# A change to a kernel

A Trainium2 kernel in raw Bass. Each change is traced through the code before it is run; then its result is given, and at the end why.

## The inputs

The reference program's inputs, by name, type and shape:

~~~text
L0_attn_hidden_states: float32 [2, 1024, 256]
L0_attn_Wx: float32 [128, 256]
L0_attn_bx: float32 [128]
L0_attn_Wz: float32 [512, 256]
L0_attn_bz: float32 [512]
L0_attn_conv_w: float32 [512, 1, 4]
L0_attn_conv_b: float32 [512]
L0_attn_WB: float32 [128, 256]
L0_attn_WC: float32 [512, 256]
L0_attn_Wdt_down: float32 [128, 256]
L0_attn_Wdt: float32 [512, 128]
L0_attn_bdt: float32 [512]
L0_attn_A_log: float32 [512, 16]
L0_attn_D: float32 [512]
L0_attn_Wout: float32 [256, 512]
L0_attn_bout: float32 [256]
L0_ffn_gate_kernel: float32 [256, 8]
L0_ffn_w0_kernel: float32 [8, 256, 512]
L0_ffn_w1_kernel: float32 [8, 256, 512]
L0_ffn_wo_kernel: float32 [8, 512, 256]
L0_c: float32 [2, 256]
L0_wmod: float32 [256, 1536]
~~~

## The kernel

This version passes the check below. Parts that the changes do not touch are left out, as marked.

~~~python
from contextlib import ExitStack
import numpy as np
import concourse.bass as bass
from concourse import mybir
F32 = mybir.dt.float32
BF16 = mybir.dt.bfloat16
U32 = mybir.dt.uint32
I32 = mybir.dt.int32
ALU = mybir.AluOpType
ACT = mybir.ActivationFunctionType
AX = mybir.AxisListType
P = 128
NB = 2
L = 1024
DM = 256
DIN = 512
DXB = 128
DS = 16
DC = 4
NE = 8
MLP = 512
T = NB * L
NT = T // P
NTB = L // P
KD = DM // P
CH = DIN // P
HF = 512
BLK = P // DS
GRP = 64
NBK = GRP // BLK
NG = NB * DIN // GRP
# ... lines 32 to 42 stand in the diff
        def sb(name, shape, dt=F32):
            return ctx.enter_context(nc.sbuf_tensor(name, shape, dt))
        def sem(name):
            return ctx.enter_context(nc.semaphore(name))
        xs_dram = nc.dram_tensor("expert_in_scratch", (NS * P, DM), F32, kind="Internal").ap()
        ys_dram = nc.dram_tensor("expert_out_scratch", (NS * P, DM), F32, kind="Internal").ap()
# ... lines 49 to 51 left out
        PS = ctx.enter_context(nc.psum_tensor("PS", [P, 8, HF], F32))
        x_tok = sb("x_tok", [P, NT, DM])
        hT = sb("hT", [P, KD, T])
        uT = sb("uT", [P, NB * CH, L])
        col = sb("col", [P, NCOL])
        bdt2 = sb("bdt2", [P, CH])
# ... lines 58 to 67 stand in the diff
        row = sb("row", [P, DM])
        gate_sb = sb("gate_sb", [P, KD, NE])
        wz_sb = sb("wz_sb", [P, KD, DIN])
        wout_sb = sb("wout_sb", [P, CH, DM])
        w12 = sb("w12", [P, 4, NT])
        posu = sb("posu", [P, 2, NT], U32)
        etab = sb("etab", [P, NS], I32)
        nhalf = sb("nhalf", [P, NT])
        stat = sb("stat", [P, NT, 6])
        mv = sb("mv", [P, NT, 2])
        rstd = sb("rstd", [P, NT])
# ... lines 79 to 81 left out
        def carve(area, size):
            at = [0]
            def take(n, dt=F32):
                words = n if dt is not BF16 else n // 2
                a = area[:, at[0]:at[0] + words]
                at[0] += words
                assert at[0] <= size, at[0]
                return a if dt is F32 else a.bitcast(dt)
            return take
        take = carve(Y, NB * CH * L)
        xn = take(2 * 4 * DM).rearrange("p (r t n) -> p r t n", r=2, t=4)
# ... lines 93 to 100 left out
        take = carve(pool, POOL)
# ... lines 102 to 115 left out
        take = carve(pool, POOL)
# ... lines 117 to 125 left out
        take = carve(pool, POOL)
        w0_sb = take(NE * KD * MLP).rearrange("p (e k n) -> p e k n", e=NE, k=KD)
        w1_sb = take(NE * KD * MLP).rearrange("p (e k n) -> p e k n", e=NE, k=KD)
        v_st = take(2 * DIN).rearrange("p (r k n) -> p r k n", r=2, k=CH)
        x2n = take(2 * DM).rearrange("p (r n) -> p r n", r=2)
        x2m = take(2 * DM).rearrange("p (r n) -> p r n", r=2)
# ... lines 132 to 140 stand in the diff
        tri = take(P, BF16)
        ones = take(P, BF16)
        tots = take(NT * NE).rearrange("p (t n) -> p t n", t=NT)
        pre = take((NT + 1) * NE).rearrange("p (t n) -> p t n", t=NT + 1)
        cnt = take(NE)
        cnti = take(NE, I32)
        off = take(NE + 1)
# ... lines 148 to 151 left out
        ef = take(NS)
        h2row = hT[:, :, :].rearrange("p k n -> p (k n)").rearrange("p (t n) -> p t n", t=NT)
        wo_sb = Y[:, :].rearrange("p (e k n) -> p e k n", e=NE, k=KM)
        take = carve(uT[:, :, :].rearrange("p c n -> p (c n)"), NB * CH * L)
# ... lines 156 to 160 left out
        yo = take(2 * DM).rearrange("p (r n) -> p r n", r=2)
        back_rows = pool[:, 0:2 * NT * DM].rearrange("p (r t n) -> p r t n", r=2, t=NT)
        x_in, small_in, w_in, sels_in = sem("x_in"), sem("small_in"), sem("w_in"), sem("sels_in")
        silu_c, c_wide, mod_mm, mod_step = sem("silu_c"), sem("c_wide"), sem("mod_mm"), sem("mod_step")
        col_done, zero_done, nhalf_done = sem("col_done"), sem("zero_done"), sem("nhalf_done")
        stat_done, aggr_done, rstd_done = sem("stat_done"), sem("aggr_done"), sem("rstd_done")
        xn_done, turned, h_done = sem("xn_done"), sem("turned"), sem("h_done")
        six_mm, six_copied, x_mm, dt_mm = (sem(n) for n in ("six_mm", "six_copied", "x_mm", "dt_mm"))
        xpad_done, u_done, conv_step = sem("xpad_done"), sem("u_done"), sem("conv_step")
        sp_abs, sp_exp, sp_w, sp_ln, sp_k, sp_sub, sp_min = (
            sem(n) for n in ("sp_abs", "sp_exp", "sp_w", "sp_ln", "sp_k", "sp_sub", "sp_min"))
        dt_free, delta_done, du_done = sem("dt_free"), sem("delta_done"), sem("du_done")
        hi_done, r1_done, mid_done, lo_done = (sem(n) for n in ("hi_done", "r1_done", "mid_done", "lo_done"))
        parts_out = [sem(f"parts_out{r}") for r in range(4)]
        B_out, C_out = sem("B_out"), [sem("C_out0"), sem("C_out1")]
        a_over, b_over, c_over, passed = sem("a_over"), sem("b_over"), sem("c_over"), sem("passed")
        sel_done, stk_free = sem("sel_done"), sem("stk_free")
        stk_in, brep_in = [sem("stk_in0"), sem("stk_in1")], [sem("brep_in0"), sem("brep_in1")]
        crep_in = [sem(f"crep_in{h}") for h in range(4)]
# ... lines 180 to 202 stand in the diff
        @block.sync
        def _(sp):
            sp.dma_start(x_tok[:, :, :], x_dram).then_inc(x_in, 16)
            sp.dma_start(cT_sb, cT.rearrange("(k p) n -> p k n", p=P)).then_inc(small_in, 16)
# ... lines 207 to 213 stand in the diff
            for dst, src in ((wdd_sb, wdd), (wx_sb, wx), (wB_sb, wB), (wC_sb, wC), (wz_sb[:, :, :], wz),
                             (wout_sb[:, :, :], wout), (gate_sb[:, :, :], gate)):
                sp.dma_start(dst, src.rearrange("(k p) n -> p k n", p=P)).then_inc(w_in, 16)
# ... lines 217 to 224 stand in the diff
            for r in range(2):
                sp.sem_inc(C_out[r], 16)
            sp.sem_inc(B_out, 16)
            with sp.Fori(0, NB) as b:
                def C_to_dram(c):
                    sp.wait_ge(six_copied, b * SIX + (2 + c + 2))
                    sp.dma_start(C_dram[bass.ds(b * DIN + c * P, P), :], C_st[:, c % 2, :]).then_inc(C_out[c % 2], 16)
                sp.wait_ge(six_copied, b * SIX + 3)
                sp.dma_start(B_dram[bass.ds(b * DXB, P), :], B_st).then_inc(B_out, 16)
# ... lines 234 to 249 left out
            sp.sem_inc(stk_free, 2)
            sp.sem_inc(ysum_done, 2 * NBK)
# ... lines 252 to 269 left out
            for dst, src in ((w0_sb, w0), (w1_sb, w1)):
                for e in range(NE):
                    sp.dma_start(dst[:, e], src[e].rearrange("(k p) n -> p k n", p=P)).then_inc(w01_in, 16)
            sp.wait_ge(c_over, 4)
            for e in range(NE):
                sp.dma_start(wo_sb[:, e], wo[e].rearrange("(k p) n -> p k n", p=P)).then_inc(wo_in, 16)
# ... lines 276 to 298 stand in the diff
            pe.wait_ge(c_wide, KD * NB)
            for j in range(6 * KD):
                for k in range(KD):
                    m = pe.matmul(PS[:, 0, NB * j:NB * j + NB], wmod_sb[:, k, P * j:P * j + P], sc[:, k, :],
# ... lines 303 to 310 left out
            pe.sem_inc(h_done, 4)
# ... lines 312 to 321 left out
            pe.sem_inc(six_copied, 1)
            pe.sem_inc(dt_free, 1)
            pe.sem_inc(xpad_done, 2)
            with pe.Fori(0, NB) as b:
                def project(bank, k_chunks, w, rhs, done):
# ... lines 327 to 329 left out
                    m.then_inc(done, 1)
# ... lines 331 to 361 left out
            pe.sem_inc(sz_done, 2)
# ... lines 363 to 370 left out
            pe.sem_inc(scan_done, 2)
            pe.sem_inc(dbu_done, 2)
            pe.sem_inc(exp_done, 1)
            pe.sem_inc(yev_done, 1)
            def front(g2, r, k):
# ... lines 376 to 389 left out
                if k == NBK - 1:
                    pe.wait_ge(dl_mm, n)
                    pe.sem_inc(stk_free, 1)
# ... lines 393 to 411 left out
            for r in range(2):
                for k in range(NBK):
                    if k + LAG < NBK:
                        front(NG // 2 - 1, r, k + LAG)
                    elif r == 0:
                        front(NG // 2 - 1, 1, k + LAG - NBK)
# ... lines 418 to 438 stand in the diff
            pe.matmul(PS[:, 7, 0:NT * NE], ones, ohs, start=True, stop=True).then_inc(count_mm, 1)
            pe.drain().then_inc(c_over, 1)
            def turn(s2, r):
                pe.wait_ge(xg_in[r], s2 * 16 + 16)
                pe.wait_ge(xT_done, s2 * 2 + (r + 1))
                for k in range(KD):
                    m = pe.transpose(PS[:, 0, P * k:P * k + P], xg[:, r, P * k:P * k + P], ident[:, :])
                m.then_inc(xT_mm, 1)
            def expert_of(s2, r):
                return pe.value_load(etab[0:1, bass.ds(s2 * 2 + r, 1)], min_val=0, max_val=NE - 1)
            def hidden(s2, r):
# ... lines 450 to 460 stand in the diff
                for k in range(KM):
                    m = pe.transpose(PS[:, 1, P * k:P * k + P], inter[:, r, P * k:P * k + P], ident[:, :])
                m.then_inc(iT_mm, 1)
            def outward(s2, r):
                e = expert_of(s2, r)
                pe.wait_ge(iT_done, s2 * 2 + (r + 2))
                pe.wait_ge(yo_done, s2 * 2 + (r + 1))
                for k in range(KM):
                    m = pe.matmul(PS[:, 6 + r, 0:DM], intT[:, r, k, :],
                                  wo_sb[:, bass.ds(e, 1), k, :].rearrange("p e n -> p (e n)"), start=k == 0, stop=k == KM - 1)
                m.then_inc(oe_mm, 1)
            pe.wait_ge(c_over, 4)
            pe.wait_ge(w01_in, 16 * 2 * NE)
            pe.wait_ge(wo_in, 16 * NE)
            pe.sem_inc(xT_done, 1)
            pe.sem_inc(inter_done, 2)
            pe.sem_inc(iT_done, 1)
            pe.sem_inc(yo_done, 2)
# ... lines 479 to 496 stand in the diff
            act.activation(sc, cT_sb, ACT.Silu).then_inc(silu_c, 1)
            for b in range(NB):
                act.activation(negA[:, b, :], col[:, AL:NCOL], ACT.Exp).then_inc(col_done, 1)
            act.wait_ge(mod_step, 3)
            with act.Fori(0, NB) as b:
                for j in range(2):
                    act.wait_ge(turned, b * 2 + (j + 1 + 2))
                    for k in range(KD):
                        act.activation(hT[:, k, bass.ds(b * L + j * HF, HF)], PS[:, 4 + 2 * j + k, :], ACT.Identity,
                                       bias=modc[:, k, bass.ds(b, 1)], scale=modc[:, KD + k, bass.ds(b, 1)]).then_inc(h_done, 1)
            act.wait_ge(zero_done, 2)
            with act.Fori(0, NB) as b:
                def copy_six(use, dst):
                    act.wait_ge(six_mm, b * SIX + (use + 1))
                    act.activation(dst, pair(6), ACT.Copy).then_inc(six_copied, 1)
# ... lines 512 to 521 left out
                def exp_abs(c):
# ... lines 523 to 526 left out
                    act.activation(spa[:, c % 2, :], spa[:, c % 2, :], ACT.Exp, scale=-1.0).then_inc(sp_exp, 1)
# ... lines 528 to 533 left out
                def hi(i):
# ... lines 535 to 542 left out
                    act.activation(parts[:, i % 4, 0, :], src, ACT.Copy).then_inc(hi_done, 1)
                def mid(i):
                    act.wait_ge(r1_done, b * ITEMS + (i + 1 + 3))
                    act.activation(parts[:, i % 4, 1, :], r1[:, i % 2, :], ACT.Copy).then_inc(mid_done, 1)
# ... lines 547 to 596 left out
            act.activation(sel[0:96], sels_f[0:96], ACT.Copy).then_inc(sel_done, 1)
            act.sem_inc(prod_done, 2)
            decay = negA[:, :, :].rearrange("p b n -> p (b n)")
            with act.Fori(0, NG // 2) as g2:
                for n in range(2 * NBK):
                    act.wait_ge(dl_mm, g2 * (2 * NBK) + (n + 1))
                    act.wait_ge(scan_done, g2 * (2 * NBK) + (n + 1))
                    act.activation(da[:, n % 2, :], pair(0), ACT.Exp,
# ... lines 605 to 613 stand in the diff
            act.drain().then_inc(c_over, 1)
            def take_rows(s2, r):
                act.wait_ge(xT_mm, s2 * 2 + (r + 1))
                act.wait_ge(h01_mm, s2 * 2 + (r + 1))
# ... lines 618 to 630 stand in the diff
                act.sem_inc(yo_out[r], 16)
# ... lines 632 to 646 stand in the diff
            dve.wait_ge(silu_c, 1)
            for k in range(KD):
                for b in range(NB):
                    dve.tensor_scalar(sc_wide[:, k, b, :], ident[:, :], 0.0, sc[:, k, b:b + 1], ALU.mult, ALU.add).then_inc(c_wide, 1)
            dve.memset(zrow[:, :], 0.0).then_inc(zero_rows, 1)
# ... lines 652 to 654 left out
            dve.tensor_scalar(bdt2[:, :], col[:, BDT:BDT + CH], 2.0, None, ALU.mult).then_inc(zero_done, 1)
            dve.wait_ge(col_done, NB)
            dve.tensor_scalar(negA[:, :, :], negA[:, :, :], -1.0, None, ALU.mult).then_inc(col_done, 1)
            dve.wait_ge(x_in, 16)
            with dve.Fori(0, NT) as t:
                dve.bn_stats(stat[:, bass.ds(t, 1), :], x_tok[:, bass.ds(t, 1), :]).then_inc(stat_done, 1)
            dve.wait_ge(stat_done, NT)
            for t in range(NT):
                dve.bn_aggr(mv[:, t, :], stat[:, t, :]).then_inc(aggr_done, 1)
            dve.wait_ge(mod_mm, 1)
            dve.tensor_copy(modc[:, :, :], PS[:, 0, 0:6 * KD * NB].rearrange("p (j b) -> p j b", b=NB)).then_inc(mod_step, 1)
            dve.wait_ge(mod_step, 1)
            for n, j in ((1, KD), (2, 4 * KD)):
                dve.tensor_scalar(modc[:, j:j + KD, :], modc[:, j:j + KD, :], 1.0, None, ALU.add).then_inc(mod_step, 1)
            dve.tensor_copy(grow[:, :, :, :].rearrange("p b i n -> p (b i n)"),
                            PS[:, 1:5, :].rearrange("p a n -> p (a n)")).then_inc(mod_step, 1)
            dve.wait_ge(mod_step, 4)
            gates = grow[:, :, 0:2, :].rearrange("p b i n -> p b (i n)")
            dve.tensor_scalar(grow[:, :, 2, :], grow[:, :, 2, :], 1.0, None, ALU.add).then_inc(mod_step, 1)
            dve.tensor_scalar(gate_tmp[:, 0], gates, 0.0, 2.0, ALU.is_ge, ALU.mult).then_inc(mod_step, 1)
            dve.scalar_tensor_tensor(gate_tmp[:, 1], gates, -1.0, gates, ALU.mult, ALU.max).then_inc(mod_step, 1)
# ... lines 676 to 678 left out
            dve.scalar_tensor_tensor(gates, gate_tmp[:, 0], -1.0, gate_tmp[:, 1], ALU.add, ALU.mult).then_inc(mod_step, 1)
            dve.wait_ge(rstd_done, 2)
            dve.sem_inc(turned, 2)
            with dve.Fori(0, NB) as b:
                for j in range(2):
                    dve.wait_ge(turned, b * 2 + (j + 1))
                    for t in range(4):
                        at = b * NTB + (4 * j + t)
                        dve.tensor_scalar(xn[:, j, t:t + 1, :], x_tok[:, bass.ds(at, 1), :], mv[:, bass.ds(at, 1), 0],
                                          rstd[:, bass.ds(at, 1)], ALU.subtract, ALU.mult).then_inc(xn_done, 1)
            dve.sem_inc(u_done, 2)
            dve.sem_inc(r1_done, 3)
            dve.sem_inc(lo_done, 2)
            with dve.Fori(0, NB) as b:
                def conv(c):
                    dve.wait_ge(xpad_done, b * CH + (c + 3))
                    dve.wait_ge(u_done, b * CH + (c + 1))
                    for k in range(DC):
                        tap = col[:, CW + DC * c + k:CW + DC * c + k + 1]
                        if k == 0:
                            dve.tensor_scalar(acc[:, c % 2, :], xpad[:, c % 2, k:k + L], tap, None, ALU.mult).then_inc(conv_step, 1)
                        else:
                            dve.wait_ge(conv_step, b * (CH * DC) + (c * DC + k))
                            dve.scalar_tensor_tensor(acc[:, c % 2, :], xpad[:, c % 2, k:k + L], tap, acc[:, c % 2, :],
                                                     ALU.mult, ALU.add).then_inc(conv_step, 1)
# ... lines 704 to 717 left out
                def rest(i):
# ... lines 719 to 721 left out
                    dve.tensor_tensor(r1[:, i % 2, :], src[:, i // 2 % 2, :], parts[:, i % 4, 0, :],
                                      ALU.subtract).then_inc(r1_done, 1)
# ... lines 724 to 747 left out
            def drive(g2, r, k):
# ... lines 749 to 753 left out
                dve.tensor_tensor(dbu[:, k % 2, :], pair(2 + 2 * (k % 2)), brep[:, r, :], ALU.mult).then_inc(dbu_done, 1)
            def scan(g2, r, k):
# ... lines 756 to 759 left out
                dve.tensor_tensor_scan(hst[:, k % 2, :], da[:, k % 2, :], dbu[:, k % 2, :], 0.0,
                                       ALU.mult, ALU.add).then_inc(scan_done, 1)
            def leave(g2):
                dve.wait_ge(ysum_done, g2 * (2 * NBK) + 4 * NBK)
                chunk = uT[:, bass.ds(g2, 1), :].rearrange("p c n -> p (c n)")
                dve.scalar_tensor_tensor(chunk, chunk, Dcol[:, bass.ds(g2, 1)], pair(6), ALU.mult, ALU.add).then_inc(yev_done, 1)
# ... lines 766 to 775 left out
            with dve.Fori(1, NG // 2) as g2:
                chunk_of_blocks(g2, False)
            leave(NG // 2 - 1)
            dve.drain().then_inc(b_over, 1)
# ... lines 780 to 844 stand in the diff
            settled()
            step(dve.tensor_tensor(ohs, oh[:, 0].rearrange("p t n -> p (t n)"), oh[:, 1].rearrange("p t n -> p (t n)"), ALU.add))
            assert route[0] == ROUTE["picked"]
            dve.wait_ge(count_mm, 1)
# ... lines 849 to 858 left out
            step(dve.tensor_copy(cnt, cnti))
            step(dve.memset(off[:, 0:1], 0.0))
            for e in range(NE - 1):
                settled()
# ... lines 863 to 873 stand in the diff
            settled()
            for i in range(2):
                step(dve.tensor_tensor(ohp[:, i], oh[:, i], place, ALU.mult))
            settled()
# ... lines 878 to 882 left out
            dve.sem_inc(placed, 1)
            dve.wait_ge(ex_done, 1)
            step(dve.tensor_scalar(w12[:, 2, :], w12[:, 1, :], 1.0, None, ALU.add))
            settled()
            step(dve.reciprocal(w12[:, 2, :], w12[:, 2, :]))
            settled()
            step(dve.tensor_tensor(w12[:, 3, :], w12[:, 1, :], w12[:, 2, :], ALU.mult))
            settled()
# ... lines 891 to 896 stand in the diff
                dve.wait_ge(iT_mm, s2 * 2 + (r + 3))
                dve.wait_ge(oe_mm, s2 * 2 + (r + 1))
                dve.tensor_copy(intT[:, r].rearrange("p k n -> p (k n)"), PS[:, 1, :]).then_inc(iT_done, 1)
            dve.wait_ge(c_over, 4)
# ... lines 901 to 928 stand in the diff
            gp.wait_ge(nhalf_done, 1)
            gp.wait_ge(aggr_done, NT)
            gp.tensor_scalar(rstd[:, :], mv[:, :, 1], EPS, None, ALU.add).then_inc(rstd_done, 1)
            gp.wait_ge(rstd_done, 1)
            gp.tensor_tensor(rstd[:, :], rstd[:, :], nhalf[:, :], ALU.pow).then_inc(rstd_done, 1)
            with gp.Fori(0, NB) as b:
                def corrected(c):
                    gp.wait_ge(sp_k, b * CH + (c + 1))
                    gp.tensor_tensor(spl[:, c % 2, :], spl[:, c % 2, :], spw[:, c % 2, :], ALU.subtract).then_inc(sp_sub, 1)
                def times_u(c):
                    gp.wait_ge(delta_done, b * CH + (c + 1))
                    gp.wait_ge(u_done, b * CH + (c + 3))
                    gp.tensor_tensor(spa[:, c % 2, :], delta[:, c % 2, :],
                                     uT[:, bass.ds(b * CH + c, 1), :].rearrange("p c n -> p (c n)"), ALU.mult).then_inc(du_done, 1)
                def low(i):
                    gp.wait_ge(mid_done, b * ITEMS + (i + 1))
                    gp.tensor_tensor(parts[:, i % 4, 2, :], r1[:, i % 2, :], parts[:, i % 4, 1, :], ALU.subtract).then_inc(lo_done, 1)
# ... lines 946 to 954 left out
            with gp.Fori(0, NG) as g:
                for k in range(NBK):
                    gp.wait_ge(scan_done, g * NBK + (k + 3))
                    if k % 2 == 0:
                        gp.wait_ge(crep_in[k // 2], g * 16 + 16)
                    gp.wait_ge(ysum_done, g * NBK + (k + 1 + 2 * NBK - 4))
# ... lines 961 to 1006 stand in the diff
    from concourse import mybir as _mybir
    from concourse.bass_utils import run_bass_kernel_spmd as _run
    a = {k[3:]: _np.asarray(v) for k, v in inputs.items()}
    at = {k.replace("attn_", ""): v for k, v in a.items()}
# ... lines 1011 to 1016 left out
    cols = _np.concatenate([by_channel(repeated(at["bx"])), by_channel(at["conv_b"]), by_channel(at["bdt"]),
                            by_channel(at["D"]), by_channel(at["bz"]), by_channel(at["conv_w"].reshape(DIN, DC)),
                            at["A_log"].reshape(DIN // BLK, BLK, DS).transpose(2, 1, 0).reshape(P, -1)], axis=1)
    rows = _np.broadcast_to(at["bout"][None], (P, DM))
# ... lines 1021 to 1027 stand in the diff
    m = _np.arange(P)
    for part in range(PARTS):
        for j in range(4):
            sels[32 * part + BLK * j + m % BLK, j, m] = 1
# ... lines 1032 to 1047 left out
~~~

## The check

Each version is built for the chip and then run in the instruction-level simulator with its race detector on. The run must end, and the outputs must be finite and agree with the reference within bounds. A version can fail by a data race, a semaphore race, a deadlock, NaN or inf, wrong values, a read of memory that it has not written, or a refusal by the build. The simulator fills memory that was never written with NaN and refuses most reads of bytes that still belong to an earlier tile. The race detector takes semaphore waits and drains, with what follows from them, as order. Queue order serves between TensorE's matmuls and transposes, except in the row-tile case below; on another engine it does not order a compute instruction's write after an earlier compute instruction's read, whatever the distance. It also counts as data races, when nothing orders them, two engines on one PSUM bank and 32-partition quadrant, reads included; two matmuls from different row tiles of one tiling mode into one bank and quadrant; and two Pool instructions in which different Q7 cores both read or both write the same 16 partitions, the cores being counted from each operand's start partition. A wait on an engine's compute instruction covers its earlier compute instructions. Most reads of SBUF or PSUM bytes last written under another tensor's name are refused, padding included.

## Change 1, to the kernel above

~~~diff
--- before.py
+++ after.py
@@ -32,11 +32,14 @@
 PARTS = 3
 KM = MLP // P
 LAG = 3
-NS = 40
+NS = (2 * T - NE) // P + NE
 EPS = 1e-5
 BX, CB, BDT, DD, BZ, CW, AL = 0, CH, 2 * CH, 3 * CH, 4 * CH, 5 * CH, 5 * CH + CH * DC
 NCOL = AL + DIN // BLK
-CI8, CI40, CYW, CTRI = P, P + NE, P + NE + NS, P + NE + NS + 2 * P - BLK
+CI8, CIS, CYW, CTRI = P, P + NE, P + NE + NS, P + NE + NS + 2 * P - BLK
+SPAIRS = (NS - 3) // 2
+ZS = 3
+assert NS % 2 and NS % ZS == 0
 def adaln_mamba_moe(nc, x, cols, rows, consts, sels, cT, wmod, wx, wz, wB, wC, wdd, wdt, wout, gate, w0, w1, wo, out):
     ctx = ExitStack()
     with ctx:
@@ -58,10 +61,10 @@
         negA = sb("negA", [P, NB, DIN // BLK])
         ident = sb("ident", [P, P])
         iota8 = sb("iota8", [P, NE])
-        iota40 = sb("iota40", [P, NS])
+        iota_s = sb("iota_s", [P, NS])
         tri_f = sb("tri_f", [P, P])
         ywide = sb("ywide", [P, 2 * P - BLK])
-        zrow = sb("zrow", [P, 4 * DM])
+        zrow = sb("zrow", [P, ZS * DM])
         Dcol = sb("Dcol", [P, NB * CH])
         modc = sb("modc", [P, 6 * KD, NB])
         grow = sb("grow", [P, NB, 4, DM])
@@ -132,9 +135,8 @@
         h2s = take(2 * KD * P).rearrange("p (r k n) -> p r k n", r=2, k=KD)
         top8 = take(NT * 8).rearrange("p (t n) -> p t n", t=NT)
         idxf = take(NT * 8).rearrange("p (t n) -> p t n", t=NT)
-        m8 = take(2 * 8).rearrange("p (r n) -> p r n", r=2)
-        i8 = take(2 * 8, U32).rearrange("p (r n) -> p r n", r=2)
-        lgt = take(2 * NE).rearrange("p (r n) -> p r n", r=2)
+        i8 = take(NT * 8, U32).rearrange("p (t n) -> p t n", t=NT)
+        lgt = take(NT * NE).rearrange("p (t n) -> p t n", t=NT)
         oh = take(2 * NT * NE).rearrange("p (r t n) -> p r t n", r=2, t=NT)
         take = carve(Y, NB * CH * L)
         ohs = take(NT * NE, BF16)
@@ -180,23 +182,22 @@
         dl_mm, du_mm, exp_done, dbu_done = sem("dl_mm"), sem("du_mm"), sem("exp_done"), sem("dbu_done")
         scan_done, prod_done, ysum_done, yev_done = sem("scan_done"), sem("prod_done"), sem("ysum_done"), sem("yev_done")
         d_done, zero_rows, xs_zeroed, z_mm, sz_done = (sem(n) for n in ("d_done", "zero_rows", "xs_zeroed", "z_mm", "sz_done"))
-        c_step, o_mm, h2_mm, g_mm, rs_step, h2_done = (
-            sem(n) for n in ("c_step", "o_mm", "h2_mm", "g_mm", "rs_step", "h2_done"))
-        route_step, count_mm, ex_done = sem("route_step"), sem("count_mm"), sem("ex_done")
+        v_done, o_mm, x2_step, aggr2_done, rstd2_done = (
+            sem(n) for n in ("v_done", "o_mm", "x2_step", "aggr2_done", "rstd2_done"))
+        m_step, kept, h2_mm, h2_done, g_mm = (sem(n) for n in ("m_step", "kept", "h2_mm", "h2_done", "g_mm"))
+        route_step, count_mm, ex_done, max_done, index_done = (
+            sem(n) for n in ("route_step", "count_mm", "ex_done", "max_done", "index_done"))
         w01_in, wo_in, sent, xg_in = sem("w01_in"), sem("wo_in"), sem("sent"), [sem("xg_in0"), sem("xg_in1")]
-        xT_mm, xT_done, h01_mm, sil_done, inter_done = (sem(n) for n in ("xT_mm", "xT_done", "h01_mm", "sil_done", "inter_done"))
+        xT_mm, xT_done, h0_mm, h01_mm, sil_done, inter_done = (sem(n) for n in ("xT_mm", "xT_done", "h0_mm", "h01_mm", "sil_done", "inter_done"))
         iT_mm, iT_done, oe_mm, yo_done = (sem(n) for n in ("iT_mm", "iT_done", "oe_mm", "yo_done"))
         yo_out = [sem("yo_out0"), sem("yo_out1")]
         placed, weighed, fin_done, out_done = sem("placed"), sem("weighed"), sem("fin_done"), sem("out_done")
-        got = [sem(f"got{q}") for q in range(4)]
+        got = [sem(f"got{q}") for q in range(NT // 2)]
         ITEMS = 2 * CH
         SIX = 2 + CH
         def pair(bank):
             return PS[:, bank:bank + 2, :].rearrange("p a n -> p (a n)")
-        ROUTE = dict(gap=3, picked=6)
-        STEPS = ("v", "ob", "og", "x2", "st", "ag", "xn", "lg", "mx", "mi", "km", "ki")
-        def stepped(name, j, it):
-            return it * (2 * len(STEPS)) + (2 * STEPS.index(name) + j + 1)
+        ROUTE = dict(gap=5, picked=8)
         x_dram = x.rearrange("(t p) n -> p t n", p=P)
         out_dram = out.rearrange("(t p) n -> p t n", p=P)
         block = ctx.enter_context(nc.Block())
@@ -207,7 +208,7 @@
             sp.dma_start(wmod_sb, wmod.rearrange("(k p) n -> p k n", p=P)).then_inc(small_in, 16)
             sp.dma_start(ident[:, :], consts[:, 0:P]).then_inc(small_in, 16)
             sp.dma_start(iota8[:, :], consts[:, CI8:CI8 + NE]).then_inc(small_in, 16)
-            sp.dma_start(iota40[:, :], consts[:, CI40:CI40 + NS]).then_inc(small_in, 16)
+            sp.dma_start(iota_s[:, :], consts[:, CIS:CIS + NS]).then_inc(small_in, 16)
             sp.dma_start(ywide[:, :], consts[:, CYW:CYW + 2 * P - BLK]).then_inc(small_in, 16)
             sp.dma_start(tri_f[:, :], consts[:, CTRI:CTRI + P]).then_inc(small_in, 16)
             sp.dma_start(col[:, :], cols).then_inc(small_in, 16)
@@ -217,8 +218,8 @@
             sp.dma_start(wdt_sb, wdt).then_inc(w_in, 16)
             sp.dma_start(row[:, :], rows).then_inc(w_in, 16)
             sp.wait_ge(zero_rows, 1)
-            for i in range(NS // 4):
-                sp.dma_start(xs_dram[4 * P * i:4 * P * i + 4 * P, :].rearrange("(n p) c -> p n c", p=P),
+            for i in range(NS // ZS):
+                sp.dma_start(xs_dram[ZS * P * i:ZS * P * i + ZS * P, :].rearrange("(n p) c -> p n c", p=P),
                              zrow[:, :].rearrange("p (n c) -> p n c", c=DM)).then_inc(xs_zeroed, 16)
             for r in range(4):
                 sp.sem_inc(parts_out[r], 64)
@@ -276,23 +277,18 @@
             sp.wait_ge(sent, 16 * 2 * NT)
             def rows_in(slot, r):
                 sp.dma_start(xg[:, r, :], xs_dram[bass.ds(slot * P, P), :]).then_inc(xg_in[r], 16)
-            def rows_out(slot, r):
-                sp.wait_ge(yo_done, slot + 3)
-                sp.dma_start(ys_dram[bass.ds(slot * P, P), :], yo[:, r, :]).then_inc(yo_out[r], 16)
             rows_in(0, 0)
             rows_in(1, 1)
-            with sp.Fori(0, NS // 2 - 1) as s2:
+            with sp.Fori(0, SPAIRS) as s2:
                 for r in range(2):
                     sp.wait_ge(xT_mm, s2 * 2 + (r + 1))
                     rows_in(s2 * 2 + (r + 2), r)
-                for r in range(2):
-                    rows_out(s2 * 2 + r, r)
-            for r in range(2):
-                rows_out(NS - 2 + r, r)
-            with sp.Fori(0, NT // 4) as t4:
-                sp.wait_ge(fin_done, t4 * 4 + 4)
-                sp.dma_start(out_dram[:, bass.ds(t4 * 4, 4), :], x_tok[:, bass.ds(t4 * 4, 4), :]).then_inc(out_done, 16)
-            sp.wait_ge(out_done, 16 * (NT // 4))
+            sp.wait_ge(xT_mm, NS - 2)
+            rows_in(NS - 1, 0)
+            with sp.Fori(0, NT // 2) as t2:
+                sp.wait_ge(fin_done, t2 * 2 + 2)
+                sp.dma_start(out_dram[:, bass.ds(t2 * 2, 2), :], x_tok[:, bass.ds(t2 * 2, 2), :]).then_inc(out_done, 16)
+            sp.wait_ge(out_done, 16 * (NT // 2))
         @block.tensor
         def _(pe):
             pe.wait_ge(silu_c, 1)
@@ -418,21 +414,25 @@
                     back(NG // 2 - 1, r, k)
             pe.drain().then_inc(b_over, 1)
             pe.wait_ge(b_over, 4)
-            with pe.Fori(0, NT // 2) as it:
+            with pe.Fori(0, NT // 2) as t:
                 for j in range(2):
-                    pe.wait_ge(c_step, stepped("v", j, it))
+                    pe.wait_ge(v_done, t * 2 + (j + 1))
                     for k in range(CH):
                         m = pe.matmul(PS[:, j, 0:DM], v_st[:, j, k, :], wout_sb[:, k, :], start=k == 0, stop=k == CH - 1)
                     m.then_inc(o_mm, 1)
+            pe.sem_inc(h2_done, 2)
+            with pe.Fori(0, NT // 2) as t:
                 for j in range(2):
-                    pe.wait_ge(rs_step, it * 10 + (3 * j + 6))
+                    pe.wait_ge(m_step, t * 4 + (2 * j + 2))
+                    pe.wait_ge(h2_done, t * 2 + (j + 1))
                     for k in range(KD):
                         m = pe.transpose(PS[:, 2 + j, P * k:P * k + P], x2m[:, j, P * k:P * k + P], ident[:, :])
                     m.then_inc(h2_mm, 1)
                 for j in range(2):
-                    pe.wait_ge(h2_done, it * 2 + (j + 1))
+                    pe.wait_ge(h2_done, t * 2 + (j + 3))
                     for k in range(KD):
-                        m = pe.matmul(PS[:, 4 + j, 0:NE], h2s[:, j, k, :], gate_sb[:, k, :], start=k == 0, stop=k == KD - 1)
+                        m = pe.matmul(PS[:, 4, bass.ds(t * (2 * NE) + j * NE, NE)], h2s[:, j, k, :], gate_sb[:, k, :],
+                                      start=k == 0, stop=k == KD - 1)
                     m.then_inc(g_mm, 1)
             pe.wait_ge(route_step, ROUTE["picked"])
             pe.matmul(PS[:, 6, 0:NT * NE], tri, ohs, start=True, stop=True)
@@ -450,11 +450,11 @@
                 e = expert_of(s2, r)
                 pe.wait_ge(xT_done, s2 * 2 + (r + 2))
                 pe.wait_ge(inter_done, s2 * 2 + (r + 1))
-                for bank, w in ((2 + 2 * r, w0_sb), (3 + 2 * r, w1_sb)):
+                for bank, w, ready in ((2 + 2 * r, w0_sb, h0_mm), (3 + 2 * r, w1_sb, h01_mm)):
                     for k in range(KD):
                         m = pe.matmul(PS[:, bank, :], xgT[:, r, k, :],
                                       w[:, bass.ds(e, 1), k, :].rearrange("p e n -> p (e n)"), start=k == 0, stop=k == KD - 1)
-                m.then_inc(h01_mm, 1)
+                    m.then_inc(ready, 1)
             def turn_inter(s2, r):
                 pe.wait_ge(inter_done, s2 * 2 + (r + 3))
                 pe.wait_ge(iT_done, s2 * 2 + (r + 1))
@@ -479,18 +479,21 @@
             turn(0, 0)
             turn(0, 1)
             hidden(0, 0)
-            with pe.Fori(0, NS // 2 - 1) as s2:
+            with pe.Fori(0, SPAIRS) as s2:
                 for r in range(2):
                     turn(s2 + 1, r)
                     turn_inter(s2, r)
                     hidden(s2 + r, 1 - r)
                     outward(s2, r)
-            last = NS // 2 - 1
-            turn_inter(last, 0)
-            hidden(last, 1)
-            outward(last, 0)
-            turn_inter(last, 1)
-            outward(last, 1)
+            turn(SPAIRS + 1, 0)
+            turn_inter(SPAIRS, 0)
+            hidden(SPAIRS, 1)
+            outward(SPAIRS, 0)
+            turn_inter(SPAIRS, 1)
+            hidden(SPAIRS + 1, 0)
+            outward(SPAIRS, 1)
+            turn_inter(SPAIRS + 1, 0)
+            outward(SPAIRS + 1, 0)
         @block.scalar
         def _(act):
             act.wait_ge(small_in, 16 * 8)
@@ -605,9 +608,11 @@
                                    scale=decay[:, bass.ds(g2 * (2 * NBK) + n, 1)]).then_inc(exp_done, 1)
             act.drain().then_inc(b_over, 1)
             act.wait_ge(b_over, 4)
-            with act.Fori(0, NT // 2) as it:
+            act.sem_inc(g_mm, 2)
+            with act.Fori(0, NT // 2) as t:
                 for j in range(2):
-                    act.wait_ge(h2_mm, it * 2 + (j + 1))
+                    act.wait_ge(h2_mm, t * 2 + (j + 3))
+                    act.wait_ge(g_mm, t * 2 + (j + 1))
                     act.activation(h2s[:, j], PS[:, 2 + j, 0:DM].rearrange("p (k n) -> p k n", k=KD), ACT.Copy).then_inc(h2_done, 1)
             act.wait_ge(route_step, ROUTE["gap"])
             act.activation(w12[:, 1, :], w12[:, 0, :], ACT.Exp).then_inc(ex_done, 1)
@@ -618,13 +623,15 @@
                 act.activation(xgT[:, r], PS[:, 0, 0:DM].rearrange("p (k n) -> p k n", k=KD),
                                ACT.Copy).then_inc(xT_done, 1)
             def silu_h(s2, r):
-                act.wait_ge(h01_mm, s2 * 2 + (r + 3))
+                act.wait_ge(h0_mm, s2 * 2 + (r + 1))
                 act.wait_ge(inter_done, s2 * 2 + (r + 1))
                 act.activation(sil[:, r, :], PS[:, 2 + 2 * r, :], ACT.Silu).then_inc(sil_done, 1)
             def leave(s2, r):
                 act.wait_ge(oe_mm, s2 * 2 + (r + 3))
                 act.wait_ge(yo_out[r], s2 * 16 + 16)
                 act.activation(yo[:, r, :], PS[:, 6 + r, 0:DM], ACT.Copy).then_inc(yo_done, 1)
+                act.wait_ge(yo_done, s2 * 2 + (r + 3))
+                act.dma_start(ys_dram[bass.ds(s2 * (2 * P) + r * P, P), :], yo[:, r, :]).then_inc(yo_out[r], 16)
             act.wait_ge(c_over, 4)
             act.sem_inc(h01_mm, 2)
             for r in range(2):
@@ -632,15 +639,20 @@
             take_rows(0, 0)
             take_rows(0, 1)
             silu_h(0, 0)
-            with act.Fori(0, NS // 2 - 1) as s2:
+            with act.Fori(0, SPAIRS) as s2:
                 for r in range(2):
                     take_rows(s2 + 1, r)
                     silu_h(s2 + r, 1 - r)
                     leave(s2, r)
-            last = NS // 2 - 1
-            silu_h(last, 1)
-            leave(last, 0)
-            leave(last, 1)
+            take_rows(SPAIRS + 1, 0)
+            silu_h(SPAIRS, 1)
+            leave(SPAIRS, 0)
+            silu_h(SPAIRS + 1, 0)
+            leave(SPAIRS, 1)
+            leave(SPAIRS + 1, 0)
+            for t in range(NT):
+                act.wait_ge(got[t // 2], 16 * 4)
+                act.activation(back_rows[:, 1, t, :], back_rows[:, 1, t, :], ACT.Copy, scale=w12[:, 3, t:t + 1]).then_inc(weighed, 1)
         @block.vector
         def _(dve):
             dve.wait_ge(small_in, 16 * 8)
@@ -780,65 +792,73 @@
             dve.wait_ge(b_over, 4)
             y4 = uT[:, :, :].rearrange("p (b c) n -> p b c n", b=NB)
             sz4 = szT.rearrange("p (b c) n -> p b c n", b=NB)
+            dve.sem_inc(o_mm, 2)
+            with dve.Fori(0, NB) as b:
+                def gated(t, j):
+                    def tokens(a):
+                        return a[:, bass.ds(b, 1), :, bass.ds(t * (2 * P) + j * P, P)].rearrange("p b c n -> p (b c) n")
+                    dve.wait_ge(o_mm, b * NTB + t * 2 + (j + 1))
+                    dve.tensor_tensor(v_st[:, j], tokens(y4), tokens(sz4), ALU.mult).then_inc(v_done, 1)
+                def attended(t, j, following):
+                    rows_j = x_tok[:, bass.ds(b * NTB + t * 2 + j, 1), :]
+                    at = b * (4 * NTB) + t * 8 + 4 * j
+                    dve.wait_ge(o_mm, b * NTB + t * 2 + (j + 3))
+                    dve.tensor_tensor(x2n[:, j, :], PS[:, j, 0:DM], row[:, :], ALU.add).then_inc(x2_step, 1)
+                    if following:
+                        gated(t + 1, j)
+                    dve.wait_ge(x2_step, at + 1)
+                    dve.tensor_tensor(x2n[:, j:j + 1, :], x2n[:, j:j + 1, :], grow[:, bass.ds(b, 1), 0, :], ALU.mult).then_inc(x2_step, 1)
+                    dve.wait_ge(x2_step, at + 2)
+                    dve.tensor_tensor(rows_j, rows_j, x2n[:, j:j + 1, :], ALU.add).then_inc(x2_step, 1)
+                    dve.wait_ge(x2_step, at + 3)
+                    dve.sem_inc(passed, 1)
+                    dve.bn_stats(stat[:, bass.ds(b * NTB + t * 2 + j, 1), :], rows_j).then_inc(x2_step, 1)
+                gated(0, 0)
+                gated(0, 1)
+                with dve.Fori(0, NTB // 2 - 1) as t:
+                    attended(t, 0, True)
+                    attended(t, 1, True)
+                attended(NTB // 2 - 1, 0, False)
+                attended(NTB // 2 - 1, 1, False)
+            dve.wait_ge(x2_step, 4 * NT)
+            for t in range(NT):
+                dve.bn_aggr(mv[:, t, :], stat[:, t, :]).then_inc(aggr2_done, 1)
+            dve.wait_ge(rstd2_done, 2)
+            dve.sem_inc(h2_mm, 2)
+            dve.sem_inc(kept, 2)
             with dve.Fori(0, NB) as b:
                 with dve.Fori(0, NTB // 2) as t:
-                    it = b * (NTB // 2) + t
-                    def done(name, j):
-                        dve.wait_ge(c_step, stepped(name, j, it))
-                    def rows_of(j):
-                        return x_tok[:, bass.ds(b * NTB + t * 2 + j, 1), :]
-                    def tokens(a, j):
-                        return a[:, bass.ds(b, 1), :, bass.ds(t * (2 * P) + j * P, P)].rearrange("p b c n -> p (b c) n")
                     for j in range(2):
-                        dve.tensor_tensor(v_st[:, j], tokens(y4, j), tokens(sz4, j), ALU.mult).then_inc(c_step, 1)
-                    for j in range(2):
-                        dve.wait_ge(o_mm, it * 2 + (j + 1))
-                        dve.tensor_tensor(x2n[:, j, :], PS[:, j, 0:DM], row[:, :], ALU.add).then_inc(c_step, 1)
-                    for j in range(2):
-                        done("ob", j)
-                        dve.tensor_tensor(x2n[:, j:j + 1, :], x2n[:, j:j + 1, :], grow[:, bass.ds(b, 1), 0, :], ALU.mult).then_inc(c_step, 1)
-                    for j in range(2):
-                        done("og", j)
-                        dve.tensor_tensor(rows_of(j), rows_of(j), x2n[:, j:j + 1, :], ALU.add).then_inc(c_step, 1)
-                    for j in range(2):
-                        done("x2", j)
-                        dve.sem_inc(passed, 1)
-                        dve.bn_stats(stat[:, j, :], rows_of(j)).then_inc(c_step, 1)
-                    for j in range(2):
-                        done("st", j)
-                        dve.sem_inc(passed, 1)
-                        dve.bn_aggr(mv[:, j, :], stat[:, j, :]).then_inc(c_step, 1)
-                    for j in range(2):
-                        dve.wait_ge(rs_step, it * 10 + (2 * j + 2))
-                        dve.tensor_scalar(x2n[:, j:j + 1, :], rows_of(j), mv[:, j, 0:1], rstd[:, j:j + 1],
-                                          ALU.subtract, ALU.mult).then_inc(c_step, 1)
-                    for j in range(2):
-                        dve.wait_ge(g_mm, it * 2 + (j + 1))
-                        dve.tensor_copy(lgt[:, j, :], PS[:, 4 + j, 0:NE]).then_inc(c_step, 1)
-                    for j in range(2):
-                        done("lg", j)
-                        dve.sem_inc(passed, 1)
-                        dve.max(m8[:, j, :], lgt[:, j, :]).then_inc(c_step, 1)
-                    for j in range(2):
-                        done("mx", j)
-                        dve.sem_inc(passed, 1)
-                        dve.max_index(i8[:, j, :], m8[:, j, :], lgt[:, j, :]).then_inc(c_step, 1)
-                    for j in range(2):
-                        dve.tensor_copy(top8[:, bass.ds(b * NTB + t * 2 + j, 1), :], m8[:, j:j + 1, :]).then_inc(c_step, 1)
-                    for j in range(2):
-                        done("mi", j)
-                        dve.tensor_copy(idxf[:, bass.ds(b * NTB + t * 2 + j, 1), :], i8[:, j:j + 1, :]).then_inc(c_step, 1)
+                        tile = b * NTB + t * 2 + j
+                        row_j = slice(j, j + 1)
+                        dve.scalar_tensor_tensor(x2n[:, row_j, :], x_tok[:, bass.ds(tile, 1), :], mv[:, bass.ds(tile, 1), 0],
+                                                 grow[:, bass.ds(b, 1), 2, :], ALU.subtract, ALU.mult).then_inc(m_step, 1)
+                        dve.wait_ge(m_step, b * (2 * NTB) + t * 4 + (2 * j + 1))
+                        dve.wait_ge(h2_mm, b * NTB + t * 2 + (j + 1))
+                        dve.wait_ge(kept, b * NTB + t * 2 + (j + 1))
+                        dve.scalar_tensor_tensor(x2m[:, row_j, :], x2n[:, row_j, :], rstd[:, bass.ds(tile, 1)],
+                                                 grow[:, bass.ds(b, 1), 3, :], ALU.mult, ALU.add).then_inc(m_step, 1)
             route = [0]
             def step(ins):
                 ins.then_inc(route_step, 1)
                 route[0] += 1
             def settled():
                 dve.wait_ge(route_step, route[0])
-            dve.wait_ge(c_step, stepped("ki", 1, NT // 2 - 1))
+            dve.wait_ge(g_mm, 2 + NT)
+            step(dve.tensor_copy(lgt.rearrange("p t n -> p (t n)"), PS[:, 4, 0:NT * NE]))
             step(dve.tensor_copy(tri, tri_f[:, :]))
             step(dve.memset(ones, 1.0))
+            settled()
+            for t in range(NT):
+                dve.max(top8[:, t, :], lgt[:, t, :]).then_inc(max_done, 1)
+            for t in range(NT):
+                dve.wait_ge(max_done, t + 1)
+                dve.max_index(i8[:, t, :], top8[:, t, :], lgt[:, t, :]).then_inc(index_done, 1)
+            dve.wait_ge(index_done, NT)
+            step(dve.tensor_copy(idxf, i8))
             step(dve.tensor_tensor(w12[:, 0, :], top8[:, :, 1], top8[:, :, 0], ALU.subtract))
             assert route[0] == ROUTE["gap"]
+            settled()
             for i in range(2):
                 step(dve.tensor_tensor(oh[:, i], iota8[:, :].unsqueeze(1).broadcast_to([P, NT, NE]),
                                        idxf[:, :, i:i + 1].broadcast_to([P, NT, NE]), ALU.is_equal))
@@ -863,11 +883,11 @@
                 step(dve.tensor_tensor(off[:, e + 1:e + 2], off[:, e:e + 1], cnt[:, e:e + 1], ALU.add))
             settled()
             step(dve.tensor_scalar(offr, off[:, 0:NE], float(P), None, ALU.mult))
-            step(dve.tensor_scalar(ef, iota40[:, :], off[:, 1:2], None, ALU.is_ge))
+            step(dve.tensor_scalar(ef, iota_s[:, :], off[:, 1:2], None, ALU.is_ge))
             step(dve.tensor_tensor(place, PS[:, 6, 0:NT * NE].rearrange("p (t n) -> p t n", n=NE), pre[:, 0:NT, :], ALU.add))
             for e in range(2, NE):
                 settled()
-                step(dve.scalar_tensor_tensor(ef, iota40[:, :], off[:, e:e + 1], ef, ALU.is_ge, ALU.add))
+                step(dve.scalar_tensor_tensor(ef, iota_s[:, :], off[:, e:e + 1], ef, ALU.is_ge, ALU.add))
             settled()
             step(dve.tensor_copy(etab[:, :], ef))
             step(dve.tensor_tensor(place, place, offr.unsqueeze(1).broadcast_to([P, NT, NE]), ALU.add))
@@ -891,6 +911,7 @@
             dve.drain().then_inc(c_over, 1)
             def gate_h(s2, r):
                 dve.wait_ge(sil_done, s2 * 2 + (r + 1))
+                dve.wait_ge(h01_mm, s2 * 2 + (r + 3))
                 dve.wait_ge(iT_mm, s2 * 2 + (r + 1))
                 dve.tensor_tensor(inter[:, r, :], sil[:, r, :], PS[:, 3 + 2 * r, :], ALU.mult).then_inc(inter_done, 1)
             def take_inter(s2, r):
@@ -901,28 +922,23 @@
             dve.sem_inc(iT_mm, 2)
             dve.sem_inc(oe_mm, 2)
             gate_h(0, 0)
-            with dve.Fori(0, NS // 2 - 1) as s2:
+            with dve.Fori(0, SPAIRS) as s2:
                 for r in range(2):
                     take_inter(s2, r)
                     gate_h(s2 + r, 1 - r)
-            last = NS // 2 - 1
-            take_inter(last, 0)
-            gate_h(last, 1)
-            take_inter(last, 1)
-            for q in range(4):
-                t4 = slice(4 * q, 4 * q + 4)
-                b = q // 2
-                dve.wait_ge(got[q], 16 * 8)
-                step(dve.tensor_tensor(back_rows[:, 0, t4, :], back_rows[:, 0, t4, :],
-                                       w12[:, 2, t4].unsqueeze(2).broadcast_to([P, 4, DM]), ALU.mult))
+            take_inter(SPAIRS, 0)
+            gate_h(SPAIRS, 1)
+            take_inter(SPAIRS, 1)
+            gate_h(SPAIRS + 1, 0)
+            take_inter(SPAIRS + 1, 0)
+            for t in range(NT):
+                mine = back_rows[:, 0, t, :]
+                dve.wait_ge(weighed, t + 1)
+                step(dve.scalar_tensor_tensor(mine, mine, w12[:, 2, t:t + 1], back_rows[:, 1, t, :], ALU.mult, ALU.add))
                 settled()
-                dve.wait_ge(weighed, q + 1)
-                step(dve.tensor_tensor(back_rows[:, 0, t4, :], back_rows[:, 0, t4, :], back_rows[:, 1, t4, :], ALU.add))
+                step(dve.tensor_tensor(mine, mine, grow[:, t // NTB, 1, :], ALU.mult))
                 settled()
-                step(dve.tensor_tensor(back_rows[:, 0, t4, :], back_rows[:, 0, t4, :],
-                                       grow[:, b, 1:2, :].broadcast_to([P, 4, DM]), ALU.mult))
-                settled()
-                dve.tensor_tensor(x_tok[:, t4, :], x_tok[:, t4, :], back_rows[:, 0, t4, :], ALU.add).then_inc(fin_done, 4)
+                dve.tensor_tensor(x_tok[:, t, :], x_tok[:, t, :], mine, ALU.add).then_inc(fin_done, 1)
         @block.gpsimd
         def _(gp):
             gp.memset(nhalf[:, :], -0.5).then_inc(nhalf_done, 1)
@@ -961,46 +977,30 @@
                     gp.tensor_tensor(prod[:, k % 4, :], hst[:, k % 2, :], crep[:, k // 2, :], ALU.mult).then_inc(prod_done, 1)
             gp.drain().then_inc(b_over, 1)
             gp.wait_ge(b_over, 4)
-            with gp.Fori(0, NB) as b:
-                with gp.Fori(0, NTB // 2) as t:
-                    it = b * (NTB // 2) + t
-                    for j in range(2):
-                        gp.wait_ge(c_step, stepped("ag", j, it))
-                        gp.sem_inc(passed, 1)
-                        gp.tensor_scalar(rstd[:, j:j + 1], mv[:, j, 1:2], EPS, None, ALU.add).then_inc(rs_step, 1)
-                        gp.wait_ge(rs_step, it * 10 + (2 * j + 1))
-                        gp.tensor_tensor(rstd[:, j:j + 1], rstd[:, j:j + 1], nhalf[:, 0:1], ALU.pow).then_inc(rs_step, 1)
-                    for j in range(2):
-                        row_j = slice(j, j + 1)
-                        gp.wait_ge(c_step, stepped("xn", j, it))
-                        gp.sem_inc(passed, 1)
-                        gp.tensor_tensor(x2n[:, row_j, :], x2n[:, row_j, :], grow[:, bass.ds(b, 1), 2, :], ALU.mult).then_inc(rs_step, 1)
-                        gp.wait_ge(rs_step, it * 10 + (3 * j + 5))
-                        gp.sem_inc(passed, 1)
-                        gp.tensor_tensor(x2m[:, row_j, :], x2n[:, row_j, :], grow[:, bass.ds(b, 1), 3, :], ALU.add).then_inc(rs_step, 1)
-                        gp.wait_ge(rs_step, it * 10 + (3 * j + 6))
-                        gp.sem_inc(passed, 1)
-                        gp.tensor_copy(h2row[:, bass.ds(b * NTB + t * 2 + j, 1), :], x2m[:, row_j, :]).then_inc(rs_step, 1)
-            gp.wait_ge(rs_step, 10 * (NT // 2))
+            gp.wait_ge(aggr2_done, NT)
+            gp.tensor_scalar(rstd[:, :], mv[:, :, 1], EPS, None, ALU.add).then_inc(rstd2_done, 1)
+            gp.wait_ge(rstd2_done, 1)
+            gp.tensor_tensor(rstd[:, :], rstd[:, :], nhalf[:, :], ALU.pow).then_inc(rstd2_done, 1)
+            with gp.Fori(0, NT // 2) as t:
+                for j in range(2):
+                    gp.wait_ge(m_step, t * 4 + (2 * j + 2))
+                    gp.sem_inc(passed, 1)
+                    gp.tensor_copy(h2row[:, bass.ds(t * 2 + j, 1), :], x2m[:, j:j + 1, :]).then_inc(kept, 1)
+            gp.wait_ge(kept, 2 + NT)
             gp.drain().then_inc(c_over, 1)
             gp.wait_ge(placed, 1)
-            gp.wait_ge(xs_zeroed, 16 * NS // 4)
+            gp.wait_ge(xs_zeroed, 16 * NS // ZS)
             for t in range(NT):
                 for i in range(2):
                     gp.indirect_dma_start(out=xs_dram, out_offset=bass.IndirectOffsetOnAxis(ap=posu[:, i, t:t + 1], axis=0),
                                           in_=h2row[:, t, :], in_offset=None).then_inc(sent, 16)
-            gp.wait_ge(yo_out[0], 16 + 16 * (NS // 2))
+            gp.wait_ge(yo_out[0], 16 + 16 * (NS // 2 + 1))
             gp.wait_ge(yo_out[1], 16 + 16 * (NS // 2))
             for t in range(NT):
                 for i in range(2):
                     gp.indirect_dma_start(out=back_rows[:, i, t, :], out_offset=None, in_=ys_dram,
                                           in_offset=bass.IndirectOffsetOnAxis(ap=posu[:, i, t:t + 1], axis=0)
-                                          ).then_inc(got[t // 4], 16)
-            for q in range(4):
-                t4 = slice(4 * q, 4 * q + 4)
-                gp.wait_ge(got[q], 16 * 8)
-                gp.tensor_tensor(back_rows[:, 1, t4, :], back_rows[:, 1, t4, :],
-                                 w12[:, 3, t4].unsqueeze(2).broadcast_to([P, 4, DM]), ALU.mult).then_inc(weighed, 1)
+                                          ).then_inc(got[t // 2], 16)
 def kernel(**inputs):
     import numpy as _np
     import concourse.bacc as _bacc
@@ -1021,7 +1021,7 @@
     consts = _np.zeros((P, CTRI + P), _np.float32)
     consts[:, :P] = _np.eye(P)
     consts[:, CI8:CI8 + NE] = _np.arange(NE)
-    consts[:, CI40:CI40 + NS] = _np.arange(NS)
+    consts[:, CIS:CIS + NS] = _np.arange(NS)
     consts[_np.arange(P), CYW + P - BLK + _np.arange(P) % BLK] = 1
     consts[:, CTRI:] = _np.triu(_np.ones((P, P)), 1)
     sels = _np.zeros((32 * PARTS, 4, P), _np.float32)
~~~

### Trace

1. Hunks in order.
- Constants: NS = (2T-NE)//P + NE, SPAIRS, ZS, CIS, and an assert.
- Buffers: iota40 becomes iota_s, and zrow shrinks to ZS*DM. m8 goes; i8 and lgt grow to NT tiles.
- Semaphores: c_step and rs_step go. v_done, x2_step, aggr2_done, rstd2_done, m_step, kept, max_done, index_done and h0_mm come; got becomes 8; ROUTE is 5/8.
- SP: 13 zeroing DMAs, odd-slot tail, rows_out gone, output in pairs.
- PE: output projection split from h2/gate, logits all in bank 4, h0_mm split, new epilogue.
- ACT: g_mm guard, silu on h0_mm, ys DMA moved here, weighing moved here.
- DVE: attention tail, batched aggregate, fused h2, batched top-8, changed gate_h, per-tile finish.
- Pool: whole rstd, copy only, new totals.
- Host: CIS.

2. Sizes. T = 2048, so 2T-NE = 4088, 4088//128 = 31 and NS = 39. SPAIRS = 18, and 39 is odd with 39/3 = 13. Can routing need more than 39 slots? The sum of ceil(c/128) over 8 experts with total 4096 is at most 8 + floor(4088/128) = 39, and an empty expert only lowers it. Zeroing covers 13*384 = 4992 = 39*128 rows, and Pool waits for 16*39//3 = 208 = 16*13. These agree.

3. Space. The pool carve is 16384+1024+512+512+512+4*128+256 = 19712 words against 19504 before. POOL is defined in a line left out; growth is 832 bytes per partition. zrow gives back 1024. The verdict cannot rest on it.

4. Output projection. DVE preloads o_mm with 2. For tile n, `gated` waits n+1: tile 0 passes on the preload, and tile 2 needs 3, which is group 0 done, so v_st[0] is free. `attended` waits n+3: tile 0 needs 3, tile 15 needs 18 = 2+16. At b=1, gated(0,0) waits 9 = 2+7, so group 6, the previous user of v_st[0], is done. Does PE overwrite bank j under DVE's read? PE's group n+2 waits v_done >= n+3, raised by a `gated` issued after DVE's read of bank j; a wait on an engine's compute instruction covers its earlier compute instructions.

5. x2_step. at = 32b+8t+4j: tile 0 uses 0..4, tile 1 4..8, tile 7 28..32, and b=1 starts at 32. Each in-place stage waits at+1, at+2, at+3. The write of x2n[j] two tiles on follows the wait at+3, which covers the add that read it. The final wait is 64 = 4*NT. These same-engine waits matter: the Trainium skill's VectorE page warns that DRAIN alone does not protect read-after-write.

6. Statistics. stat and mv are now indexed per tile in [P,NT,6] and [P,NT,2]. Pool waits aggr2_done 16, adds EPS, waits rstd2_done 1, takes pow. DVE waits 2, which also carries its own bn_aggr writes of mv. The old phase's readers ended before b_over.

7. Fused h2. x2n = (x-mean)*grow[2], x2m = x2n*rstd+grow[3]: algebraically the old chain, shapes [P,1,256] throughout and scalars [P,1]. m_step waits 16b+4t+2j+1: 1, 3, ..., 31. Is x2n[j] rewritten while tile n-2's second op reads it? Tile n-1 waited 2n-1, and that read ended at 2n-2. x2m[j] is guarded by h2_mm >= n+1 and kept >= n+1, both preloaded 2, so tile n-2's transposes and Pool copy are done. Pool's closing wait is 18 = 2+16.

8. PE/ACT there. Transposes of tile n wait m_step 2n+2 and h2_done n+1 (preload 2, so ACT has emptied bank 2+j of tile n-2). ACT waits h2_mm n+3 and g_mm n+1, so h2s[j] is free. Gates wait h2_done n+3. Can the preloads be confused with real increments? DVE's h2_mm and kept preloads precede its first m_step; PE's h2_done preload precedes its first transpose, and ACT's g_mm preload precedes its copies. Each foreign increment follows the preload.

9. Bank 4. Tile n writes columns 8n..8n+7, tile 15 reaching 127. Each group's start clears the bank's written bits; does that lose earlier logits? The PSUM page says only bits are cleared, not data, and each earlier group is already complete. DVE reads after g_mm >= 18, when PE writes no more to it.

10. Routing counts. lgt 1, tri 2, ones 3, idxf 4, w12 subtract 5 = gap; oh twice 7, ohs 8 = picked. `settled()` precedes max; max_index waits max_done t+1; idxf waits index_done 16, and oh follows another settled. tri and the rest live in Y, perhaps over szT, but g_mm 18 follows every v_done. Element count for max is 8.

11. Expert slots on PE. Turns: slots 0, 1, then 2..37 in the loop (s2=17 gives 36, 37), then 38. SP loads 0, 1, 2..37, then waits xT_mm 37, slot 36's turn, before loading 38 into xg[0]. turn(19,0) wants xg_in[0] 320 = 20 loads*16. Hidden runs 0, loop 1..36, then 37, 38; outward 0..35, then 36, 37, 38. etab's last index is 38 of 39.

12. ACT and DVE side. take_rows: 0, 1, 2..37, 38. silu: 0, 1..36, 37, 38. leave: 0..35, 36, 37, 38. gate_h: 0, 1..36, 37, 38. take_inter: 0..35, 36, 37, 38. Does the tail lock? hidden(38) waits xT_done 40 = 1+39 and inter_done 39, slot 36's gate; ACT takes slot 38 before silu 37, and silu 38 before leave 37, while PE issues hidden 38 before outward 37. No cycle.

13. h0_mm has no preload; silu waits n+1 and reads bank 2+2r while PE writes 3+2r, another bank. gate_h waits sil_done n+1 and h01_mm n+3 = 2 preload + n+1. The preload on ACT precedes its silu, so it is ordered before DVE's wait. Hidden(n+2) waits for gate n, which waited for silu n, so both banks are empty.

14. ys DMA on ACT. Does it leave before yo is written? ACT waits yo_done n+3 = 2+n+1, its own copy's completion. Reuse waits yo_out[r] 16+16*s2. Last rows are 4864..4991. Pool waits 16+16*20 and 16+16*19: slots 0,2..38 are 20 and 1,3..37 are 19.

15. Finish. back_rows spans 8192 words, exactly w0; the gathers follow all yo_out, hence all PE reads. Each got takes 4 DMAs = 64, and ACT waits 64. DVE waits only weighed; is back_rows[0] covered? ACT's 64 includes both gathers of both tiles, so it follows. w12 was complete before c_over. Two settled waits order the in-place ops; fin_done reaches 16, SP's last wait. out_done 128 = 8*16.

16. Weighing. Every count, guard and bank traced agrees. Residual risks are the unseen POOL size, the matmul output at a register-held column of bank 4, and rounding near a top-2 tie. The riskiest new access is DVE's read of back_rows[:, 0, t] without its own got wait, closed by `act.wait_ge(got[t // 2], 16 * 4)` and `dve.wait_ge(weighed, t + 1)`. The forecast is a pass.

Verdict before the run: it passes the check (chance of passing: 87 in 100).

### Result

The version passed the check.

## Why change 1 passed

A near version failed with a data race:

~~~text
PsumBankConflict: PSUM bank conflict (core 0): PE WRITE(PS) and the earlier Activation READ(PS) both use PSUM bank 2, partitions 0-31, and nothing orders them: the earlier instruction is Activation instruction #233 and engine PE is only synchronized with Activation instructions through #232.
Prior Instruction I-2335 : ACT Activation wait:S[g_mm]>=R[Activation_tmp_2331] out=[dt.float32@pool_set+18432:[[20480, 128], [1, 256]]] in=[dt.float32@PS_set+1024:[[4096, 128], [1, 256]], 0, 1, 0] func=ActivationFunctionType.Copy  update:S[h2_done]++1
[cut]
~~~

From that version to this one:

~~~diff
--- before.py
+++ after.py
@@ -612,5 +612,5 @@
             with act.Fori(0, NT // 2) as t:
                 for j in range(2):
-                    act.wait_ge(h2_mm, t * 2 + (j + 1))
+                    act.wait_ge(h2_mm, t * 2 + (j + 3))
                     act.wait_ge(g_mm, t * 2 + (j + 1))
                     act.activation(h2s[:, j], PS[:, 2 + j, 0:DM].rearrange("p (k n) -> p k n", k=KD), ACT.Copy).then_inc(h2_done, 1)
@@ -631,4 +631,6 @@
                 act.wait_ge(yo_out[r], s2 * 16 + 16)
                 act.activation(yo[:, r, :], PS[:, 6 + r, 0:DM], ACT.Copy).then_inc(yo_done, 1)
+                act.wait_ge(yo_done, s2 * 2 + (r + 3))
+                act.dma_start(ys_dram[bass.ds(s2 * (2 * P) + r * P, P), :], yo[:, r, :]).then_inc(yo_out[r], 16)
             act.wait_ge(c_over, 4)
             act.sem_inc(h01_mm, 2)
@@ -993,12 +995,4 @@
                     gp.indirect_dma_start(out=xs_dram, out_offset=bass.IndirectOffsetOnAxis(ap=posu[:, i, t:t + 1], axis=0),
                                           in_=h2row[:, t, :], in_offset=None).then_inc(sent, 16)
-            def rows_out(s2, r):
-                gp.wait_ge(yo_done, s2 * 2 + (r + 3))
-                gp.dma_start(ys_dram[bass.ds(s2 * (2 * P) + r * P, P), :], yo[:, r, :]).then_inc(yo_out[r], 16)
-            with gp.Fori(0, SPAIRS) as s2:
-                for r in range(2):
-                    rows_out(s2, r)
-            for slot in range(2 * SPAIRS, NS):
-                rows_out(slot // 2, slot % 2)
             gp.wait_ge(yo_out[0], 16 + 16 * (NS // 2 + 1))
             gp.wait_ge(yo_out[1], 16 + 16 * (NS // 2))
~~~

The fragile place is the ACT copy out of bank 2+j. DVE issues `dve.sem_inc(h2_mm, 2)` so that its own first two writes of x2m pass their `h2_mm` wait, so a reader of the transposes must count past those 2. `act.wait_ge(h2_mm, t * 2 + (j + 3))` does so: tile n needs n+3 = 2 + (n+1), which is its own transpose group.

The near version waited for `t * 2 + (j + 1)`. Tiles 0 and 1 then pass on the preload alone, and this wait orders tile n only after group n-2. PE's side cannot help: its `h2_done` wait of n+1, also preloaded with 2, covers only copies through tile n-2. So copy n and transpose n have no order between them.

The message shows this pair: ACT Copy reads PS at +1024 (bank 2, j = 0) and updates `h2_done`; PE writes bank 2, and it is synchronized only through Activation #232, not #233. Likely this is tile 0; the message names no tile. Stale logits inputs would follow too.

The rule, that two engines on one bank and quadrant need an order, is stated by the message and by the PSUM page, which calls it a hardware error. The passing count comes from the code.

The trace in hindsight. The forecast was right. Step 8 decided it: it has `h2_mm` n+3 on ACT, and step 7 has the preload of 2. But it concludes only "so h2s[j] is free"; it never says that n+3 puts the copy after its own transposes, which is what the near run breaks.

Step 9 is false in "when PE writes no more to it": `hidden` writes bank 2+2r, which is 4 for r = 1, after `c_over` 4. The DVE read precedes DVE's drain into `c_over`, so it stays safe.

Step 3 left POOL open and step 10 guessed "perhaps over szT". The pass settles that POOL suffices, that the build takes the register-held column of bank 4, and that the tested values agree. It says nothing about a chip.

To carry over. When a change preloads a semaphore so that a producer may start, recount every wait on that semaphore: a consumer that relies on such a wait for the data that a real increment announces must wait for the preload plus its own item, here n+3 and not n+1.
